# A change to a kernel

A Trainium2 kernel in raw Bass. Each change is traced through the code before it is run; then its result is given, and at the end why.

## The inputs

From the reference program:

~~~python
kernel_name = 'mk_adj_preln_d2_adj_256_6cda51'
~~~

The reference program's inputs, by name, type and shape:

~~~text
x: float32 [8, 2048, 256]
adj: int32 [2048, 2048]
L0_gnn_Wq: float32 [256, 256]
L0_gnn_bq: float32 [256]
L0_gnn_Wk: float32 [256, 256]
L0_gnn_bk: float32 [256]
L0_gnn_Wv: float32 [256, 256]
L0_gnn_bv: float32 [256]
L0_gnn_Wo: float32 [256, 256]
L0_gnn_bo: float32 [256]
L0_gnn_gamma: float32 [256]
L0_gnn_beta: float32 [256]
L1_gnn_W: float32 [256, 256]
L1_gnn_a: float32 [512, 1]
~~~

## The kernel

This version passes the check below. Parts that the changes do not touch are left out, as marked.

~~~python
from contextlib import ExitStack
import concourse.bass as bass
from concourse import mybir
F32 = mybir.dt.float32
F16 = mybir.dt.float16
BF16 = mybir.dt.bfloat16
U8 = mybir.dt.uint8
I32 = mybir.dt.int32
ALU = mybir.AluOpType
ACT = mybir.ActivationFunctionType
AX_X = mybir.AxisListType.X
RMAX = bass.bass_isa.ReduceOp.max
P = 128
# ... lines 14 to 17 left out
SLOPE = 0.2
R_CAP = 100.0
CREDIT = 16
def gnn_two_layers(nc, x, adj_t, wq_t, bq, wk_t, bk, wv_t, bv, wo_t, bo, gamma, beta, w1, a1, out):
    B, N, F = x.shape
    G = 512
    T = G // P
    NG = N // G
    NB = N // P
# ... lines 27 to 29 left out
    PAIRS = HEADS // 2
    CHUNK = 256
    CH = N // CHUNK
    CB = CHUNK // P
    SLOTS = CH * PAIRS
# ... lines 35 to 37 left out
    PROJ = 6
    W1C = F + 2
    TURNS = 7
    HC = F + 1
    kq_d = nc.dram_tensor("kq_scratch", (B + 1, 4, F, N), F16, kind="Internal").ap()
    x1_d = nc.dram_tensor("x1_scratch", (B, N, F), F32, kind="Internal").ap()
    s1_d = nc.dram_tensor("s1_scratch", (B, NB, P), F32, kind="Internal").ap()
# ... lines 45 to 47 left out
    with ExitStack() as ctx:
        def sb(name, shape, dt):
            return ctx.enter_context(nc.sbuf_tensor(name, shape, dt))
        def pb(name, shape):
            return ctx.enter_context(nc.psum_tensor(name, shape, F32))
        def sem(name):
            return ctx.enter_context(nc.semaphore(name))
# ... lines 55 to 69 left out
        ks = sb("ks", [P, HEADS, N], F16)
        v = sb("v", [P, NB, F], F32)
        h2 = sb("h2", [P, NB, HC], F32)
# ... lines 73 to 79 stand in the diff
        lim_h = limits[:, :, :, :].rearrange("p i c n -> p i (c n)")
        ht = [t.rearrange("p a n -> p (a n)").bitcast(F16).rearrange("p (s n) -> p s n", s=2)
              for t in (lim_h[:, 0:1, :], nums[:, 6:8, :])]
        qs = sb("qs", [P, 2, HEADS, G], F16)
        probs = sb("probs", [P, 4, CB * G], F32)
        kq_s = [t.rearrange("p a n -> p (a n)").bitcast(F16).rearrange("p (i k n) -> p i k n", i=4, k=KB)
                for t in (lim_h[:, 1:3, :], probs[:, 0:2, :], lim_h[:, 1:3, :], nums[:, 12:16, :])]
        presum = sb("presum", [P, 4, G], F32)
        den_s = sb("den_s", [P, G], F32)
        den_r = sb("den_r", [P, HEADS * CHH * G // P], F32)
        inv_b = sb("inv_b", [P, PAIRS, CHH, G], F32)
        acc = sb("acc", [P, PAIRS, G], F32)
        ctx_t = sb("ctx_t", [P, PAIRS, G], F32)
        tg = sb("tg", [P, T, F], F32)
        xbg = sb("xbg", [P, T, F], F32)
# ... lines 95 to 101 stand in the diff
        s2m = sb("s2m", [P, NB], F32)
        b12 = sb("b12", [P, 2, NB], F32)
        hs, hs_r = (x1g[:, :, :].rearrange("p t f -> p (t f)")[:, i * HC:(i + 1) * HC] for i in range(2))
        hs3 = sb("hs3", [P, 3, HC], BF16)
# ... lines 106 to 108 left out
        rvec = probs[:, 2:4, :].rearrange("p a n -> p (a n)")
        prob1 = probs[:, 0:2, :].rearrange("p a (c n) -> p (a c) n", c=CB)
        scaled = presum
        ps_s = [pb(f"ps_s{i}", [P, CB * G]) for i in range(2)]
        ps_n = [pb(f"ps_n{i}", [P, G]) for i in range(2)]
        ps_d = pb("ps_d", [P, G])
        ps_x = pb("ps_x", [P, G])
        kq_ps = [ps_n[0][:, :], ps_n[1][:, :], ps_s[1][:, 0:G], ps_s[1][:, G:2 * G]]
# ... lines 117 to 128 left out
        var_a = sem("var_a")
        inv_a = sem("inv_a")
        stats_a = sem("stats_a")
        h_ready = sem("h_ready")
# ... lines 133 to 167 left out
        x1_out = sem("x1_out")
        var_u = sem("var_u")
        inv_u = sem("inv_u")
        stats_u = sem("stats_u")
        h1_ready = sem("h1_ready")
        h1t_hi = sem("h1t_hi")
        s1_turned = sem("s1_turned")
        s1_taken = sem("s1_taken")
        s1_out = sem("s1_out")
        s2_max = sem("s2_max")
# ... lines 178 to 184 stand in the diff
        scaled_ready = sem("scaled_ready")
        prob1_ready = sem("prob1_ready")
# ... lines 187 to 191 left out
        chain_a, chain_t, chain_u, chain_d, chain_s = (sem(f"chain_{x}") for x in "atuds")
        counted = [
            chain_a, chain_t, chain_u, chain_d, chain_s, *x_in, var_a, inv_a, stats_a, h_ready,
# ... lines 195 to 208 stand in the diff
        DIVIDE_SECOND = dict(zip(range(3, 7), (halfs_slots(1)[i:i + 2] for i in range(0, HALF, 2))))
        def hold(eng):
            eng.nop(nofuse=True)
        wst = [xg[0][:, 0:KB, :], xg[1][:, 0:KB, :]]
# ... lines 213 to 216 left out
        def _(sp):
# ... lines 218 to 238 left out
            def load_x(b, g, gi):
                if g >= 2:
                    sp.wait_ge(h_ready, gi - 1 + CREDIT)
                sp.dma_start(xg[g % 2], rows(x, b, g)).then_inc(x_in[g % 2], 16)
            def store_projected(b, g, gi):
                sp.wait_ge(kq_ready, 4 * gi + 4 + CREDIT)
                sp.dma_start(kq_d[b, :, :, bass.ds(g * G, G)].rearrange("i (k p) n -> p (i k) n", p=P),
                             kq_s[g][:, :, :, :].rearrange("p i k n -> p (i k) n")).then_inc(kq_out[min(g, 1)], 16)
# ... lines 247 to 255 left out
            def store_x1(b, g, gi):
                sp.wait_ge(x1_ready, gi + 1 + CREDIT)
                sp.dma_start(rows(x1_d, b, g), x1g[:, :, :]).then_inc(x1_out, 16)
            def spread(b, g, gi, half):
# ... lines 260 to 271 left out
                sp.wait_ge(normed, SLOTS * gi + HALF * half + CREDIT)
                hold(sp)
                sp.wait_ge(inv_out, 16 * (hg_i + 1) + CREDIT)
                for h in range(HEADS):
                    sp.dma_start(inv_b[h % 2 * DH:(h % 2 + 1) * DH, h // 2, :, :],
                                 inv_d[b, g, half, rows_h * h:rows_h * (h + 1), :]
                                 .rearrange("r n -> (r n)").rearrange("(a c n) -> a c n", a=1, c=CHH)
                                 .to_broadcast([DH, CHH, G])).then_inc(inv_in[h // 2], 16)
# ... lines 280 to 282 left out
            def finish_projection(b, n, g0):
                store_projected(b, NG - 1, g0 + NG - 1)
                sp.wait_ge(kq_out[0], 16 * n + CREDIT)
                hold(sp)
                sp.wait_ge(kq_out[1], 16 * (NG - 1) * n + CREDIT)
                hold(sp)
                for part in range(2):
                    sp.dma_start(ks[part * DH:(part + 1) * DH, :, :],
# ... lines 291 to 300 stand in the diff
                hold(sp)
                spread(b, 0, NG * b, 0)
# ... lines 303 to 311 left out
                gl = NG * b + NG - 1
                g0 = NG * b + NG
                nb = (b + 1) % B
                load_tail(b, NG - 1, gl)
                sp.wait_ge(normed, SLOTS * gl + HALF + CREDIT)
                hold(sp)
                load_x(nb, 0, g0)
                load_x(nb, 1, g0 + 1)
                spread(b, NG - 1, gl, 1)
                load_x(nb, 2, g0 + 2)
                store_projected(b + 1, 0, g0)
                load_x(nb, 3, g0 + 3)
                store_projected(b + 1, 1, g0 + 1)
                store_x1(b, NG - 1, gl)
                store_projected(b + 1, 2, g0 + 2)
                sp.wait_ge(s1_taken, b + 1 + CREDIT)
                sp.dma_start(s1_d[b, :, :], s1t[:, :]).then_inc(s1_out, 16)
# ... lines 329 to 335 stand in the diff
                    sp.wait_ge(out_ready, 4 * gi + CREDIT)
                    sp.dma_start(x1t[:, :, :], rows(x1_d, b, g)).then_inc(x1_in, 16)
                    store_out(b, g, gi)
            sp.wait_ge(out_done, 16 * NG * B + CREDIT)
        def work_views(work):
            return (work[:, 0:6 * T].rearrange("p (t s) -> p t s", t=T), work[:, 6 * T:8 * T].rearrange("p (t s) -> p t s", t=T),
                    work[:, 8 * T:9 * T], work[:, 9 * T:10 * T], work[:, 10 * T:11 * T])
        def variances(dve, src, work, done, chain, n):
            st, mv, var, _, _ = work_views(work)
            for t in range(T):
                last = nc.vector.bn_stats(st[:, t, :], src[:, t, :])
            last.then_inc(chain, 1)
            dve.wait_ge(chain, n + 1 + CREDIT)
            hold(dve)
            for t in range(T):
                last = nc.vector.bn_aggr(mv[:, t, :], st[:, t:t + 1, :])
            last.then_inc(chain, 1)
            dve.wait_ge(chain, n + 2 + CREDIT)
            nc.vector.tensor_scalar(var, mv[:, :, 1], EPS, None, ALU.add).then_inc(done, 1)
        def inverse_deviations(work, inv, done):
            var = work_views(work)[2]
            nc.gpsimd.tensor_tensor(inv, var, minus_half[:, :], ALU.pow).then_inc(done, 1)
        def shifts(work, inv, shift, done):
            mv = work_views(work)[1]
            nc.vector.scalar_tensor_tensor(out=shift, in0=mv[:, :, 0], scalar=-1.0, in1=inv,
                                           op0=ALU.mult, op1=ALU.mult).then_inc(done, 1)
        def norm_args(inv, shift, t):
            return dict(scale=inv[:, t:t + 1], bias=shift[:, t:t + 1])
        @block.gpsimd
        def _(pool):
# ... lines 366 to 370 left out
            nc.gpsimd.memset(h2[:, :, F:HC], 1.0).then_inc(pool_set, 1)
            pool.wait_ge(const_in, 16 * 9)
            pool.wait_ge(setup_done, 1)
            def deviations_a(gi, g):
# ... lines 375 to 414 stand in the diff
        @block.vector
        def _(dve):
# ... lines 417 to 426 left out
            for i in range(4):
# ... lines 428 to 444 left out
                nc.vector.tensor_tensor(dst[:, 1, :, :], src, dst[:, 0, :, :], ALU.subtract).then_inc(step, 1)
                dve.wait_ge(step, steps[0])
                dve.sem_inc(wst_used, 1)
            for c in range(NB):
# ... lines 449 to 454 left out
            dve.wait_ge(count_done, NB)
            for i in range(2):
                last = nc.vector.tensor_scalar(no_nb[:, i * CB * G:(i + 1) * CB * G], ps_s[i][:, :], 0.5, None, ALU.is_lt)
                if i == 1:
# ... lines 459 to 470 stand in the diff
            def project(gi, g, i):
                if i < 4:
                    dve.wait_ge(kq_hi, 4 * gi + i + 1 + CREDIT)
                    w, k = 1 - i // 2, i % 2
                    nc.vector.scalar_tensor_tensor(
                        out=kq_s[g][:, 2 * (i // 2) + 1, k, :], in0=kq_ps[i], scalar=bias_qk[:, w, k:k + 1],
                        in1=kq_s[g][:, 2 * (i // 2), k, :], op0=ALU.add, op1=ALU.subtract).then_inc(kq_ready, 1)
                    return
                dve.wait_ge(proj_ready, PROJ * gi + i + 1 + CREDIT)
                for t in range(2):
                    last = nc.vector.tensor_tensor(v[:, T * g + 2 * (i - 4) + t, :], ps_d[:, t * F:(t + 1) * F],
                                                   bv_b[:, :], ALU.add)
                last.then_inc(v_ready, 1)
            def bound(gi, u):
# ... lines 485 to 488 left out
                dve.wait_ge(num_ready, SLOTS * gi + u // 2 - 1 + CREDIT)
# ... lines 490 to 493 left out
            def invert(gi, half):
                dve.wait_ge(den_in, 64 * (2 * gi + half + 1) + CREDIT)
                nc.vector.reciprocal(den_r[:, :], den_r[:, :]).then_inc(inv_ready, 1)
            def divide(gi, slots):
                for s in slots:
                    c, p = s // PAIRS, s % PAIRS
                    dve.wait_ge(inv_in[p], 32 * (2 * gi + c // CHH + 1) + CREDIT)
                    dve.wait_ge(num_taken, SLOTS * gi + s + 1 + CREDIT)
# ... lines 502 to 504 left out
                for s in slots:
                    c, p = s // PAIRS, s % PAIRS
                    n = (halfs_slots(0) + halfs_slots(1)).index(s)
                    dve.wait_ge(divided, SLOTS * gi + n + 1 + CREDIT)
                    dve.wait_ge(normed, SLOTS * gi + n + CREDIT)
# ... lines 510 to 513 left out
                    nc.vector.tensor_tensor(dst[:, p, :], acc[:, p, :], nums[:, s, :], ALU.add).then_inc(normed, 1)
            def tail_add(gi, a):
                if a == 0:
                    dve.wait_ge(residual_ready, gi + 1 + CREDIT)
                dve.wait_ge(tail_mm, TURNS * gi + a + 1 + CREDIT)
                nc.vector.tensor_tensor(tg[:, 2 * a:2 * a + 2, :],
                                        ps_x[:, :].rearrange("p (t f) -> p t f", t=2),
                                        tg[:, 2 * a:2 * a + 2, :], ALU.add).then_inc(tail_taken, 1)
            def tail_var(gi):
                dve.wait_ge(tail_taken, TURNS * gi + 2 + CREDIT)
                variances(dve, tg, lt, var_t, chain_t, 2 * gi)
            def tail_x1(gi):
                dve.wait_ge(inv_t, gi + 1 + CREDIT)
                dve.wait_ge(x1_out, 16 * gi + CREDIT)
                _, mv, _, inv, _ = work_views(lt)
                for t in range(T):
                    last = nc.vector.scalar_tensor_tensor(out=tg[:, t, :], in0=tg[:, t, :], scalar=mv[:, t, 0:1],
                                                          in1=gamma_b[:, :], op0=ALU.subtract, op1=ALU.mult)
                last.then_inc(centred, 1)
                dve.wait_ge(centred, gi + 1 + CREDIT)
                for t in range(T):
# ... lines 535 to 542 stand in the diff
                    .then_inc(tail_taken, 1)
            def attend(gi, start, prev, more):
# ... lines 545 to 547 left out
                for s in range(SLOTS):
                    if prev:
                        finish_early(gi - 1, s)
                    if s + 1 < SLOTS:
# ... lines 552 to 556 left out
                    if prev:
                        finish_step(gi - 1, s)
                    if s == HALF:
# ... lines 560 to 580 stand in the diff
                    dve.wait_ge(agg_ready, T * gi + CREDIT)
                else:
                    dve.wait_ge(prob1_used, (NB - 1) * gi + (mb - 2 if mb < 3 else mb - 3) + CREDIT)
                nc.vector.scalar_tensor_tensor(
                    out=prob1[:, mb % 4, :], in0=scaled[:, mb % 4, :], scalar=b12[:, 1, mb:mb + 1],
                    in1=mask[:, mb, bass.ds(self_g[0] * G, G)], op0=ALU.max, op1=ALU.mult).then_inc(prob1_ready, 1)
            self_g = [0]
            def emit(gi):
                dve.wait_ge(x1_in, 16 * (gi + 1) + CREDIT)
                dve.wait_ge(out_done, 16 * gi + CREDIT)
                for t in range(T):
                    dve.wait_ge(agg_ready, T * gi + t + 1 + CREDIT)
                    dve.wait_ge(out_ready, T * gi + t + CREDIT)
                    nc.vector.reciprocal(rden[:, t:t + 1], acc1[t][:, F:HC]).then_inc(chain_d, 1)
                    dve.wait_ge(chain_d, T * gi + t + 1 + CREDIT)
# ... lines 596 to 649 stand in the diff
                        aggregate(NG * b + g, mb)
                        if mb == 2:
                            emit(NG * b + g - 1)
# ... lines 653 to 664 stand in the diff
            def project(gi, g, i, n):
                if i >= 4:
                    return
                act.wait_ge(proj_ready, PROJ * gi + i + 1 + CREDIT)
                if g == 2 and i == 0:
                    act.wait_ge(kq_out[0], 16 * n + CREDIT)
                w, k = 1 - i // 2, i % 2
                nc.scalar.activation(kq_s[g][:, 2 * (i // 2), k, :], kq_ps[i], ACT.Identity,
                                     bias=bias_qk[:, w, k:k + 1]).then_inc(kq_hi, 1)
            def exp(gi, u):
                act.wait_ge(scores_ready, UNITS * gi + u + 1 + CREDIT)
                nc.scalar.activation(ps_s[u % 2][:, :], ps_s[u % 2][:, :], ACT.Exp, scale=DH ** -0.5).then_inc(exp_ready, 1)
            def take_num(gi, s):
                act.wait_ge(num_ready, SLOTS * gi + s + 1 + CREDIT)
                act.wait_ge(normed, SLOTS * gi - (HALF if s < HALF else 0) + CREDIT)
# ... lines 680 to 684 left out
            def take_kept(gi, g):
                act.wait_ge(tail_h, gi + CREDIT)
                hold(act)
                nc.scalar.copy(kept_t[:, :].unsqueeze(1), kept[:, bass.ds(g, 1), :]).then_inc(kept_ready, 1)
            def renew_h(gi):
                act.wait_ge(tail_in, 16 * (gi + 1) + CREDIT)
                act.wait_ge(kept_ready, gi + 1 + CREDIT)
                act.wait_ge(tail_mm, TURNS * (gi - 1) + 4 + CREDIT)
                for t in range(T):
                    last = nc.scalar.activation(tg[:, t, :], xbg[:, t, :], ACT.Relu, **norm_args(kept_t[:, 0:T], kept_t[:, T:2 * T], t))
                last.then_inc(tail_h, 1)
            def rectify(gi):
                act.wait_ge(stats_u, gi + 1 + CREDIT)
                for t in range(T):
                    last = nc.scalar.activation(tg[:, t, :], x1g[:, t, :], ACT.Relu,
                                                **norm_args(*work_views(lt)[3:5], t))
                last.then_inc(h1_ready, 1)
            def tail_high(gi, k):
                act.wait_ge(tail_mm, TURNS * gi + 3 + k + CREDIT)
                nc.scalar.copy(h1t[:, 0, k, :], ps_x[:, :]).then_inc(h1t_hi, 1)
            def take_features(gi, g, a):
                act.wait_ge(tail_mm, TURNS * gi + 5 + a + CREDIT)
                hold(act)
                nc.scalar.copy(h2[:, bass.ds(T * g + 2 * a, 2), 0:F], ps_x[:, :].rearrange("p (t f) -> p t f", t=2))\
                    .then_inc(tail_taken, 1)
            def take_s(gi, g):
                act.wait_ge(tail_mm, TURNS * gi + 7 + CREDIT)
                hold(act)
                nc.scalar.copy(s12[:, :, bass.ds(T * g, T)], ps_x[:, 0:2 * T].rearrange("p (t c) -> p c t", c=2))\
                    .then_inc(tail_taken, 1)
            def tail_early(gi, g, s):
                if s == 15:
                    take_features(gi, g, 1)
            def tail_step(gi, g, s):
                if s == 0:
                    take_kept(gi, g)
                if s == 2:
                    renew_h(gi)
                if s == 11:
                    rectify(gi)
                if s in (12, 13):
                    tail_high(gi, s - 12)
                if s == 14:
                    take_features(gi, g, 0)
                if s == 15:
                    take_s(gi, g)
            def expand(gi, g, c):
                act.wait_ge(probs_ready, UNITS * gi + (HEADS * (c - 2) if c >= 3 else (-HEADS, 0, -2 * HEADS)[c]) + CREDIT)
                hold(act)
                nc.scalar.activation(limit[c % 3][:, :, :], mask[:, CB * c:CB * c + CB, bass.ds(g * G, G)],
                                     ACT.Identity, scale=EXP_HI - EXP_LO, bias=exp_lo[:, :]).then_inc(limit_ready, 1)
            def attend(gi, g, start, prev, more):
# ... lines 737 to 741 left out
                for s in range(SLOTS):
# ... lines 743 to 753 left out
                    if s == SLOTS - 1:
# ... lines 755 to 760 left out
                    if prev:
                        tail_step(gi - 1, g - 1, s)
            def scale(gi, g, mb):
                act.wait_ge(prob1_ready, NB * gi + max(mb - 3, 0) + CREDIT)
# ... lines 765 to 779 stand in the diff
                hold(act)
                attend(NG * b, 0, True, False, True)
                with act.Fori(1, NG - 1) as g:
# ... lines 783 to 802 stand in the diff
        @block.tensor
        def _(pe):
            PARTS = ((0, 0), (0, 1), (1, 0))
            pe.wait_ge(step, 1)
            for c in range(NB):
                pe.wait_ge(mask_bf_ready, c + 1)
                for g in range(NG):
                    mm = nc.tensor.matmul(ps_s[g // 2][:, G * (g % 2):G * (g % 2) + G], ones_bf[:, :],
                                          mask_bf[c % 2][:, 0:N][:, g * G:(g + 1) * G],
                                          start=(c == 0), stop=(c == NB - 1))
# ... lines 813 to 819 stand in the diff
                    pe.wait_ge(probs_ready, UNITS * gi + CREDIT)
                for k in range(KB):
                    for t in range(T):
                        mm = nc.tensor.transpose(ps_s[0][:, k * G + t * P:k * G + (t + 1) * P],
                                                 hg[:, t, k * P:(k + 1) * P], ident[:, :])
                mm.then_inc(h_turned, 1)
            def project(gi, g, i):
                h = ht[g % 2]
                if i == 0:
                    pe.wait_ge(ht_ready, gi + 1 + CREDIT)
                    if g == 0:
                        pe.wait_ge(num_taken, SLOTS * gi + CREDIT)
                if i < 4:
# ... lines 833 to 835 left out
                    for k in range(KB):
                        for a, c in PARTS:
                            mm = nc.tensor.matmul(kq_ps[i], w[:, a, k, fb * P:(fb + 1) * P], h[:, c, k * G:(k + 1) * G],
# ... lines 839 to 845 left out
                for t in range(2):
                    n = 0
                    for k in range(KB):
                        for a, c in PARTS:
                            at = k * G + (2 * (i - 4) + t) * P
                            mm = nc.tensor.matmul(ps_d[:, t * F:(t + 1) * F], h[:, a, at:at + P], wqkv[2][:, c, k, :],
# ... lines 852 to 860 stand in the diff
                    pe.wait_ge(q_in[h // 2], 64 * (gi + 1) + CREDIT)
                pe.wait_ge(probs_ready, UNITS * gi + u - 1 + CREDIT)
                for cb in range(CB):
                    for part in range(2):
                        mm = nc.tensor.matmul(ps_s[u % 2][:, cb * G:(cb + 1) * G],
# ... lines 866 to 868 left out
            def context(gi, s):
                c, p = s // PAIRS, s % PAIRS
                pe.wait_ge(probs_ready, UNITS * gi + 2 * s + 2 + CREDIT)
                pe.wait_ge(num_taken, SLOTS * gi + s - 1 + CREDIT)
# ... lines 873 to 888 left out
            def tail_out(gi, a):
                if a == 0:
                    pe.wait_ge(normed, SLOTS * (gi + 1) + CREDIT)
                pe.wait_ge(tail_taken, TURNS * gi + a + CREDIT)
                for t in range(2):
                    for k in range(KB):
                        at = (2 * a + t) * P
                        mm = nc.tensor.matmul(ps_x[:, t * F:(t + 1) * F], ctx_t[:, k, at:at + P], wo[:, k, :],
                                              start=(k == 0), stop=(k == KB - 1))
                mm.then_inc(tail_mm, 1)
            def tail_turn(gi, k):
                if k == 0:
                    pe.wait_ge(h1_ready, gi + 1 + CREDIT)
                pe.wait_ge(tail_taken, TURNS * gi + 2 + k + CREDIT)
                for t in range(T):
                    mm = nc.tensor.transpose(ps_x[:, t * P:(t + 1) * P], tg[:, t, k * P:(k + 1) * P], ident[:, :])
                mm.then_inc(tail_mm, 1)
# ... lines 906 to 913 left out
            def tail_features(gi, a):
                pe.wait_ge(tail_taken, TURNS * gi + 4 + a + CREDIT)
                for t in range(2):
                    mm = project_1(ps_x[:, t * F:(t + 1) * F], 2 * a + t, slice(0, F))
                mm.then_inc(tail_mm, 1)
            def tail_s(gi):
                pe.wait_ge(tail_taken, TURNS * gi + 6 + CREDIT)
                for t in range(T):
# ... lines 922 to 932 stand in the diff
                    tail_features(gi, 0)
                if s == 15:
                    tail_s(gi)
            def attend(gi, start, prev, more):
# ... lines 937 to 939 left out
                for s in range(SLOTS):
                    if s + 1 < SLOTS:
# ... lines 942 to 946 left out
                    if prev:
                        tail_early(gi - 1, s)
                    context(gi, s)
                    if s % PAIRS == PAIRS - 1:
                        denominator(gi, s // PAIRS)
# ... lines 952 to 976 stand in the diff
                pe.wait_ge(out_ready, T * NG * b + CREDIT)
                pe.wait_ge(ks_in, 32 * (b + 1) + CREDIT)
                attend(NG * b, True, False, True)
                with pe.Fori(1, NG - 1) as g:
# ... lines 981 to 1000 stand in the diff
    import concourse.bacc as bacc
# ... lines 1002 to 1005 left out
    B, N, F = p["x"].shape
# ... lines 1007 to 1022 left out
~~~

## The check

Each version is built for the chip and then run in the instruction-level simulator with its race detector on. The run must end, and the outputs must be finite and agree with the reference within bounds. A version can fail by a data race, a semaphore race, a deadlock, NaN or inf, wrong values, a read of memory that it has not written, or a refusal by the build. The simulator fills memory that was never written with NaN and refuses most reads of bytes that still belong to an earlier tile. The race detector takes semaphore waits and drains, with what follows from them, as order. Queue order serves between TensorE's matmuls and transposes, except in the row-tile case below; on another engine it does not order a compute instruction's write after an earlier compute instruction's read, whatever the distance. It also counts as data races, when nothing orders them, two engines on one PSUM bank and 32-partition quadrant, reads included; two matmuls from different row tiles of one tiling mode into one bank and quadrant; and two Pool instructions in which different Q7 cores both read or both write the same 16 partitions, the cores being counted from each operand's start partition. A wait on an engine's compute instruction covers its earlier compute instructions. Most reads of SBUF or PSUM bytes last written under another tensor's name are refused, padding included.

## Change 1, to the kernel above

~~~diff
--- before.py
+++ after.py
@@ -73,7 +73,7 @@
         nums = sb("nums", [P, SLOTS, G], F32)
         xg = [nums[:, 2 * i:2 * i + 2, :].rearrange("p a (t f) -> p (a t) f", f=F) for i in range(2)]
         hg = nums[:, 4:6, :].rearrange("p a (t f) -> p (a t) f", f=F)
-        ln = sb("ln", [P, 16 * T], F32)
+        ln = [sb(f"ln{i}", [P, 11 * T], F32) for i in range(2)]
         kept = sb("kept", [P, NG, 2 * T], F32)
         limits = sb("limits", [P, 3, CB, G], F32)
         limit = [limits[:, i, :, :] for i in range(3)]
@@ -95,7 +95,7 @@
         x1g = sb("x1g", [P, T, F], F32)
         h1t = sb("h1t", [P, 2, KB, G], F16)
         s12 = sb("s12", [P, 2, NB], F32)
-        lt = sb("lt", [P, 16 * T], F32)
+        lt = sb("lt", [P, 11 * T], F32)
         kept_t = sb("kept_t", [P, 2 * T], F32)
         mx = sb("mx", [P, 2], F32)
         s1t = sb("s1t", [NB, P], F32)
@@ -178,7 +178,7 @@
         s2_all = sem("s2_all")
         s2m_ready = sem("s2m_ready")
         b12_ready = sem("b12_ready")
-        s1_in = sem("s1_in")
+        s1_in = [sem(f"s1_in{i}") for i in range(2)]
         s1_cap = sem("s1_cap")
         r_ready = sem("r_ready")
         hs_ready = sem("hs_ready")
@@ -195,14 +195,22 @@
             h_turned, ht_hi, ht_ready, proj_ready, kq_hi, kq_ready, *kq_out, v_ready, ks_in, *q_in, limit_ready,
             scores_ready, exp_ready, probs_ready, presum_ready, num_ready, num_taken, den_sum, den_taken, den_in, inv_ready, inv_out, *inv_in,
             divided, normed, tail_in, kept_ready, tail_h, residual_ready, tail_mm, tail_taken, var_t, inv_t, centred, x1_ready, x1_out, var_u, inv_u,
-            stats_u, h1_ready, h1t_hi, s1_turned, s1_taken, s1_out, s2_max, s2_all, s2m_ready, b12_ready, s1_in, s1_cap, r_ready,
+            stats_u, h1_ready, h1t_hi, s1_turned, s1_taken, s1_out, s2_max, s2_all, s2m_ready, b12_ready, *s1_in, s1_cap, r_ready,
             hs_ready, scaled_ready, prob1_ready, prob1_used, agg_ready, x1_in, out_ready, out_done,
         ]
         block = ctx.enter_context(nc.Block())
-        PREPARE = (0, 1, 8, 10)
-        MADE = (0, 3, 3, 2, 1, 2, 1, 0, 0, 2, 2, 2, 1, 2, 1, 1)
-        def made_at(s):
-            return range(sum(MADE[:s]), sum(MADE[:s + 1]))
+        BETWEEN = [
+            (w.rstrip("0123456789"), int(w[len(w.rstrip("0123456789")):] or 0)) for w in (
+                "stats0 stats1 shift0 invert norm0 turn0 shift1 high0 norm1 low0 make0 make1 turn1 take0 high1 "
+                "make2 take1 low1 make3 take2 residual make4 take3 stats2 take4 make5 divide0 take5 make6 make7 "
+                "shift2 norm2 divide1 take6 make8 turn2 take7 make9 high2 divide2 take8 low2 make10 take9 divide3 "
+                "take10 make11 out0 stats3 take11 add0 out1 shift3 norm3 make12 make13 add1 var take12 turn3 take13 "
+                "high3 make14 make15 x_new take14 take15 low3 var_u make16 take16 make17 shift_u take17 rectify make18 "
+                "make19 turn_h0 low_h0 turn_h1 take18 take19 low_h1 make20 features0 take20 make21 take_f0 "
+                "features1 take21 take_f1 s take_s").split()]
+        PROJECT = [x for x in BETWEEN if x[0] in ("stats", "shift", "norm", "turn", "high", "low", "make", "take")]
+        LATE = [(w, n) for n in range(sum(w == "make" for w, _ in BETWEEN), NG * PROJ) for w in ("make", "take")]
+        R_PARTS = ((0, G), (G, N))
         def halfs_slots(half):
             return [HALF * half + PAIRS * c + p for p in range(PAIRS) for c in range(CHH)]
         DIVIDE_FIRST = dict(zip(range(11, SLOTS), (halfs_slots(0)[i:j] for i, j in ((0, 1), (1, 3), (3, 5), (5, 7), (7, 8)))))
@@ -291,10 +299,13 @@
                                  kq_d[b, part, :, :].rearrange("(h d) n -> d h n", d=DH)).then_inc(ks_in, 16)
                 for pair in range(PAIRS):
                     load_q(b, 0, pair)
-            for g in range(NG):
-                load_x(0, g, g)
-                if g >= 1:
-                    store_projected(0, g - 1, g - 1)
+            load_x(0, 0, 0)
+            load_x(0, 1, 1)
+            load_x(0, 2, 2)
+            store_projected(0, 0, 0)
+            load_x(0, 3, 3)
+            store_projected(0, 1, 1)
+            store_projected(0, 2, 2)
             finish_projection(0, 1, 0)
             with sp.Fori(0, B) as b:
                 sp.wait_ge(out_done, 16 * NG * b + CREDIT)
@@ -329,7 +340,9 @@
                 sp.wait_ge(s1_out, 16 * (b + 1) + CREDIT)
                 sp.wait_ge(x1_out, 16 * (NG * b + NG) + CREDIT)
                 hold(sp)
-                sp.dma_start(rvec, s1_d[b, :, :].rearrange("m p -> (m p)").rearrange("(a n) -> a n", a=1).to_broadcast([P, N])).then_inc(s1_in, 16)
+                for i, (at, to) in enumerate(R_PARTS):
+                    sp.dma_start(rvec[:, at:to], s1_d[b, at // P:to // P, :].rearrange("m p -> (m p)")
+                                 .rearrange("(a n) -> a n", a=1).to_broadcast([P, to - at])).then_inc(s1_in[i], 16)
                 finish_projection(b + 1, b + 2, g0)
                 with sp.Fori(0, NG) as g:
                     gi = NG * b + g
@@ -375,40 +388,43 @@
                 pool.wait_ge(var_a, gi + 1 + CREDIT)
                 pool.wait_ge(pool_set, 3)
                 pool.wait_ge(kept_ready, gi - NG + 1 + CREDIT)
-                inverse_deviations(ln, kept[:, g, 0:T], inv_a)
+                inverse_deviations(ln[g % 2], kept[:, g, 0:T], inv_a)
             def tail_step(gi, s):
-                if s == 3:
+                if s == RESIDUAL:
                     pool.wait_ge(tail_h, gi + 1 + CREDIT)
                     for t in range(T):
                         nc.gpsimd.tensor_tensor(tg[:, t, :], tg[:, t, :], bo_b[:, :], ALU.add)
                     for t in range(T):
                         last = nc.gpsimd.tensor_tensor(xbg[:, t, :], xbg[:, t, :], beta_b[:, :], ALU.add)
                     last.then_inc(residual_ready, 1)
-                if s == 9:
+                if s == VAR_T:
                     pool.wait_ge(var_t, gi + 1 + CREDIT)
                     inverse_deviations(lt, work_views(lt)[3], inv_t)
-                if s == 10:
+                if s == VAR_U:
                     pool.wait_ge(var_u, gi + 1 + CREDIT)
                     inverse_deviations(lt, work_views(lt)[3], inv_u)
+            RESIDUAL, VAR_T, VAR_U = 3, 9, 11
             def attend(gi, g, tail):
                 for s in range(SLOTS):
+                    if tail:
+                        tail_step(gi - 1, s)
                     for u in (2 * s, 2 * s + 1):
                         pool.wait_ge(probs_ready, UNITS * gi + u + 1 + CREDIT)
                         pool.wait_ge(den_sum, CH * gi + s // PAIRS + CREDIT)
                         nc.gpsimd.tensor_tensor(presum[:, u % 4, :], probs[:, u % 4, 0:G],
                                                 probs[:, u % 4, G:2 * G], ALU.add).then_inc(presum_ready, 1)
-                    if tail:
-                        tail_step(gi - 1, s)
-            for g in range(NG):
-                deviations_a(g, g)
+            for task, g in PROJECT:
+                if task == "stats":
+                    deviations_a(g, g)
             with pool.Fori(0, B) as b:
                 attend(NG * b, 0, False)
                 with pool.Fori(1, NG) as g:
                     attend(NG * b + g, g, True)
-                for s in range(SLOTS):
-                    tail_step(NG * b + NG - 1, s)
-                    if s in PREPARE:
-                        deviations_a(NG * b + NG + PREPARE.index(s), PREPARE.index(s))
+                for task, n in BETWEEN:
+                    if task == "stats":
+                        deviations_a(NG * b + NG + n, n)
+                    if task in ("residual", "var", "var_u"):
+                        tail_step(NG * b + NG - 1, dict(residual=RESIDUAL, var=VAR_T, var_u=VAR_U)[task])
                 pool.wait_ge(s2_max, b + 1 + CREDIT)
                 hold(pool)
                 nc.gpsimd.partition_all_reduce(mx[:, 1:2], mx[:, 0:1], P, RMAX).then_inc(s2_all, 1)
@@ -459,12 +475,15 @@
                     last.then_inc(setup_done, 1)
                 else:
                     link(last)
-            def prepare(gi, g, xi):
+            def stats(gi, g, xi):
                 dve.wait_ge(x_in[g % 2], 16 * xi + CREDIT)
-                dve.wait_ge(h_ready, gi + CREDIT)
-                variances(dve, xg[g % 2], ln, var_a, chain_a, 2 * gi)
+                dve.wait_ge(inv_a, gi - 1 + CREDIT)
+                dve.wait_ge(stats_a, gi - 1 + CREDIT)
+                variances(dve, xg[g % 2], ln[g % 2], var_a, chain_a, 2 * gi)
+            def shift(gi, g):
                 dve.wait_ge(inv_a, gi + 1 + CREDIT)
-                shifts(ln, kept[:, g, 0:T], kept[:, g, T:2 * T], stats_a)
+                shifts(ln[g % 2], kept[:, g, 0:T], kept[:, g, T:2 * T], stats_a)
+            def low(gi, g):
                 dve.wait_ge(ht_hi, gi + 1 + CREDIT)
                 nc.vector.tensor_tensor(ht[g % 2][:, 1, :], ps_s[0][:, :], ht[g % 2][:, 0, :], ALU.subtract)\
                     .then_inc(ht_ready, 1)
@@ -535,8 +554,12 @@
                     last = nc.vector.scalar_tensor_tensor(out=x1g[:, t, :], in0=tg[:, t, :], scalar=inv[:, t:t + 1],
                                                           in1=xbg[:, t, :], op0=ALU.mult, op1=ALU.add)
                 last.then_inc(x1_ready, 1)
+            def tail_var_u(gi):
                 dve.wait_ge(x1_ready, gi + 1 + CREDIT)
                 variances(dve, x1g, lt, var_u, chain_u, 2 * gi)
+            def tail_shift(gi):
+                dve.wait_ge(inv_u, gi + 1 + CREDIT)
+                shifts(lt, *work_views(lt)[3:5], stats_u)
             def tail_low(gi, k):
                 dve.wait_ge(h1t_hi, KB * gi + k + 1 + CREDIT)
                 nc.vector.tensor_tensor(h1t[:, 1, k, :], ps_x[:, :], h1t[:, 0, k, :], ALU.subtract)\
@@ -560,21 +583,24 @@
                         invert(gi, 0)
                     divide(gi, DIVIDE_FIRST.get(s, ()))
             def finish_early(gi, s):
-                if s in (8, 9):
-                    tail_add(gi, s - 8)
+                if s == 8:
+                    tail_add(gi, 1)
                 if s in (13, 14):
                     tail_low(gi, s - 13)
             def finish_step(gi, s):
                 if s == 0:
                     invert(gi, 1)
                 divide(gi, DIVIDE_SECOND.get(s, ()))
+                if s == 7:
+                    tail_add(gi, 0)
+                if s == 8:
+                    tail_var(gi)
                 if s == 9:
-                    tail_var(gi)
+                    tail_x1(gi)
                 if s == 10:
-                    tail_x1(gi)
+                    tail_var_u(gi)
                 if s == 11:
-                    dve.wait_ge(inv_u, gi + 1 + CREDIT)
-                    shifts(lt, *work_views(lt)[3:5], stats_u)
+                    tail_shift(gi)
             def aggregate(gi, mb):
                 dve.wait_ge(scaled_ready, NB * gi + mb + 1 + CREDIT)
                 if mb == 3:
@@ -596,54 +622,73 @@
                     nc.vector.scalar_tensor_tensor(out=og[:, t, :], in0=acc1[t][:, 0:F], scalar=rden[:, t:t + 1],
                                                    in1=x1t[:, t, :], op0=ALU.mult, op1=ALU.add).then_inc(out_ready, 1)
             S_LINKS = 5
-            def prepare_next(g0, b, g):
-                prepare(g0 + g, g, NG // 2 * b + g // 2 + 1)
-            def projections(g0, js):
-                for j in js:
-                    project(g0 + j // PROJ, j // PROJ, j % PROJ)
-            prepare_next(0, 0, 0)
-            for g in range(NG):
-                if g + 1 < NG:
-                    prepare_next(0, 0, g + 1)
-                projections(0, range(PROJ * g, PROJ * (g + 1)))
+            def task_a(g0, b, task, n):
+                if task == "stats":
+                    stats(g0 + n, n, NG // 2 * b + n // 2 + 1)
+                if task == "shift":
+                    shift(g0 + n, n)
+                if task == "low":
+                    low(g0 + n, n)
+                if task == "take":
+                    project(g0 + n // PROJ, n // PROJ, n % PROJ)
+            for task, n in PROJECT + LATE:
+                task_a(0, 0, task, n)
             with dve.Fori(0, B) as b:
                 attend(NG * b, True, False, True)
                 with dve.Fori(1, NG - 1) as g:
                     attend(NG * b + g, False, True, True)
                 gl = NG * b + NG - 1
                 attend(gl, False, True, False)
-                for s in range(SLOTS):
-                    finish_early(gl, s)
-                    finish_step(gl, s)
-                    if s in PREPARE:
-                        prepare_next(gl + 1, b + 1, PREPARE.index(s))
-                    projections(gl + 1, made_at(s))
+                for task, n in BETWEEN:
+                    task_a(gl + 1, b + 1, task, n)
+                    if task == "invert":
+                        invert(gl, 1)
+                    if task == "divide":
+                        divide(gl, halfs_slots(1)[2 * n:2 * n + 2])
+                    if task == "add":
+                        tail_add(gl, n)
+                    if task == "var":
+                        tail_var(gl)
+                    if task == "x_new":
+                        tail_x1(gl)
+                    if task == "var_u":
+                        tail_var_u(gl)
+                    if task == "shift_u":
+                        tail_shift(gl)
+                    if task == "low_h":
+                        tail_low(gl, n)
                 dve.wait_ge(tail_taken, TURNS * (gl + 1) + CREDIT)
                 nc.vector.tensor_reduce(mx[:, 0:1], s12[:, 1, :], AX_X, ALU.max).then_inc(s2_max, 1)
+                dve.wait_ge(s1_turned, b + 1 + CREDIT)
+                dve.wait_ge(s1_out, 16 * b + CREDIT)
+                nc.vector.tensor_copy(s1t[:, :], ps_x[0:NB, 0:P]).then_inc(s1_taken, 1)
+                for task, n in LATE:
+                    task_a(gl + 1, b + 1, task, n)
+                dve.wait_ge(s2_all, b + 1 + CREDIT)
+                nc.vector.tensor_scalar(s2m[:, :], s12[:, 1, :], mx[:, 1:2], None, ALU.subtract).then_inc(s2m_ready, 1)
+                for i, (at, to) in enumerate(R_PARTS):
+                    dve.wait_ge(s1_in[i], 16 * (b + 1) + CREDIT)
+                    nc.vector.tensor_scalar(rvec[:, at:to], rvec[:, at:to], mx[:, 1:2], R_CAP, ALU.add, ALU.min)\
+                        .then_inc(s1_cap, 1)
                 n = [0]
                 def link_b(ins):
                     n[0] += 1
                     ins.then_inc(chain_s, 1)
                     dve.wait_ge(chain_s, S_LINKS * b + n[0] + CREDIT)
-                dve.wait_ge(s1_turned, b + 1 + CREDIT)
-                dve.wait_ge(s1_out, 16 * b + CREDIT)
-                nc.vector.tensor_copy(s1t[:, :], ps_x[0:NB, 0:P]).then_inc(s1_taken, 1)
-                projections(gl + 1, range(made_at(SLOTS - 1).stop, NG * PROJ))
-                dve.wait_ge(x1_out, 16 * NG * (b + 1) + CREDIT)
-                link_b(nc.vector.tensor_reduce(hs[:, :], h2[:, :, :].rearrange("p m f -> p f m"), AX_X, ALU.add))
-                link_b(nc.vector.tensor_copy(hs3[:, 0, :], hs[:, :]))
-                link_b(nc.vector.tensor_tensor(hs_r[:, :], hs[:, :], hs3[:, 0, :], ALU.subtract))
-                link_b(nc.vector.tensor_copy(hs3[:, 1, :], hs_r[:, :]))
-                link_b(nc.vector.tensor_tensor(hs[:, :], hs_r[:, :], hs3[:, 1, :], ALU.subtract))
-                nc.vector.tensor_copy(hs3[:, 2, :], hs[:, :]).then_inc(hs_ready, 1)
-                dve.wait_ge(s2_all, b + 1 + CREDIT)
-                nc.vector.tensor_scalar(s2m[:, :], s12[:, 1, :], mx[:, 1:2], None, ALU.subtract).then_inc(s2m_ready, 1)
-                dve.wait_ge(s1_in, 16 * (b + 1) + CREDIT)
-                nc.vector.tensor_scalar(rvec, rvec, mx[:, 1:2], R_CAP, ALU.add, ALU.min).then_inc(s1_cap, 1)
+                def sum_features():
+                    dve.wait_ge(x1_out, 16 * NG * (b + 1) + CREDIT)
+                    link_b(nc.vector.tensor_reduce(hs[:, :], h2[:, :, :].rearrange("p m f -> p f m"), AX_X, ALU.add))
+                    link_b(nc.vector.tensor_copy(hs3[:, 0, :], hs[:, :]))
+                    link_b(nc.vector.tensor_tensor(hs_r[:, :], hs[:, :], hs3[:, 0, :], ALU.subtract))
+                    link_b(nc.vector.tensor_copy(hs3[:, 1, :], hs_r[:, :]))
+                    link_b(nc.vector.tensor_tensor(hs[:, :], hs_r[:, :], hs3[:, 1, :], ALU.subtract))
+                    nc.vector.tensor_copy(hs3[:, 2, :], hs[:, :]).then_inc(hs_ready, 1)
                 dve.wait_ge(b12_ready, 2 * b + 2 + CREDIT)
                 self_g[0] = 0
                 for mb in range(NB):
                     aggregate(NG * b, mb)
+                    if mb == NB // 4:
+                        sum_features()
                 with dve.Fori(1, NG) as g:
                     self_g[0] = g
                     for mb in range(NB):
@@ -653,12 +698,13 @@
                 emit(gl)
         @block.scalar
         def _(act):
-            def prepare(gi, g):
+            def norm(gi, g):
                 act.wait_ge(stats_a, gi + 1 + CREDIT)
                 act.wait_ge(h_turned, gi + CREDIT)
                 for t in range(T):
                     last = nc.scalar.activation(hg[:, t, :], xg[g % 2][:, t, :], ACT.Relu, **norm_args(kept[:, g, 0:T], kept[:, g, T:2 * T], t))
                 last.then_inc(h_ready, 1)
+            def high(gi, g):
                 act.wait_ge(h_turned, gi + 1 + CREDIT)
                 act.wait_ge(proj_ready, PROJ * (gi - 1) + CREDIT)
                 nc.scalar.copy(ht[g % 2][:, 0, :], ps_s[0][:, :]).then_inc(ht_hi, 1)
@@ -765,15 +811,16 @@
                 hold(act)
                 nc.scalar.activation(scaled[:, mb % 4, :], rvec[:, bass.ds(g * G, G)], ACT.Copy,
                                      scale=b12[:, 0, mb:mb + 1]).then_inc(scaled_ready, 1)
-            def projections(g0, js, n):
-                for j in js:
-                    project(g0 + j // PROJ, j // PROJ, j % PROJ, n)
+            def task_a(g0, b, task, n):
+                if task == "norm":
+                    norm(g0 + n, n)
+                if task == "high":
+                    high(g0 + n, n)
+                if task == "take":
+                    project(g0 + n // PROJ, n // PROJ, n % PROJ, b + 1)
             act.wait_ge(setup_done, 1)
-            prepare(0, 0)
-            for g in range(NG):
-                if g + 1 < NG:
-                    prepare(g + 1, g + 1)
-                projections(0, range(PROJ * g, PROJ * (g + 1)), 1)
+            for task, n in PROJECT + LATE:
+                task_a(0, 0, task, n)
             with act.Fori(0, B) as b:
                 act.wait_ge(kq_out[0], 16 * (b + 1) + CREDIT)
                 act.wait_ge(kq_out[1], 16 * (NG - 1) * (b + 1) + CREDIT)
@@ -783,20 +830,29 @@
                     attend(NG * b + g, g, False, True, True)
                 gl = NG * b + NG - 1
                 attend(gl, NG - 1, False, True, False)
-                for s in range(SLOTS):
-                    tail_early(gl, NG - 1, s)
-                    tail_step(gl, NG - 1, s)
-                    if s in PREPARE:
-                        prepare(gl + 1 + PREPARE.index(s), PREPARE.index(s))
-                    projections(gl + 1, made_at(s), b + 2)
-                projections(gl + 1, range(made_at(SLOTS - 1).stop, NG * PROJ), b + 2)
+                for task, n in BETWEEN:
+                    task_a(gl + 1, b + 1, task, n)
+                    if task == "residual":
+                        take_kept(gl, NG - 1)
+                        renew_h(gl)
+                    if task == "rectify":
+                        rectify(gl)
+                    if task == "turn_h":
+                        tail_high(gl, n)
+                    if task == "take_f":
+                        take_features(gl, NG - 1, n)
+                    if task == "take_s":
+                        take_s(gl, NG - 1)
+                for task, n in LATE:
+                    task_a(gl + 1, b + 1, task, n)
                 act.wait_ge(s2m_ready, b + 1 + CREDIT)
                 nc.scalar.activation(b12[:, 0, :], s2m[:, :], ACT.Exp).then_inc(b12_ready, 1)
                 nc.scalar.activation(b12[:, 1, :], s2m[:, :], ACT.Exp, scale=SLOPE).then_inc(b12_ready, 1)
-                act.wait_ge(s1_cap, b + 1 + CREDIT)
-                nc.scalar.activation(rvec, rvec, ACT.Exp, scale=1.0 - SLOPE).then_inc(r_ready, 1)
+                for i, (at, to) in enumerate(R_PARTS):
+                    act.wait_ge(s1_cap, 2 * b + i + 1 + CREDIT)
+                    nc.scalar.activation(rvec[:, at:to], rvec[:, at:to], ACT.Exp, scale=1.0 - SLOPE).then_inc(r_ready, 1)
                 act.wait_ge(b12_ready, 2 * b + 2 + CREDIT)
-                act.wait_ge(r_ready, b + 1 + CREDIT)
+                act.wait_ge(r_ready, 2 * b + 2 + CREDIT)
                 with act.Fori(0, NG) as g:
                     for mb in range(NB):
                         scale(NG * b + g, g, mb)
@@ -813,7 +869,7 @@
                 mm.then_inc(count_done, 1)
             pe.wait_ge(pool_set, 3)
             pe.wait_ge(setup_done, 1)
-            def prepare(gi, g):
+            def turn(gi, g):
                 pe.wait_ge(h_ready, gi + 1 + CREDIT)
                 pe.wait_ge(ht_ready, gi + CREDIT)
                 if g == 0:
@@ -852,9 +908,11 @@
                                                   start=(n == 0), stop=(n == 3 * KB - 1))
                             n += 1
                 mm.then_inc(proj_ready, 1)
-            def projections(g0, js):
-                for j in js:
-                    project(g0 + j // PROJ, j // PROJ, j % PROJ)
+            def task_a(g0, task, n):
+                if task == "turn":
+                    turn(g0 + n, n)
+                if task == "make":
+                    project(g0 + n // PROJ, n // PROJ, n % PROJ)
             def score(gi, u):
                 h, c = u % HEADS, u // HEADS
                 if c == 0 and h % 2 == 0:
@@ -922,11 +980,13 @@
                     mm = project_1(ps_x[:, 2 * t:2 * t + 2], t, slice(F, W1C))
                 mm.then_inc(tail_mm, 1)
             def tail_early(gi, s):
+                if s == 7:
+                    tail_out(gi, 0)
                 if s == 15:
                     tail_features(gi, 1)
             def tail_step(gi, s):
-                if s in (7, 8):
-                    tail_out(gi, s - 7)
+                if s == 7:
+                    tail_out(gi, 1)
                 if s in (12, 13):
                     tail_turn(gi, s - 12)
                 if s == 14:
@@ -952,25 +1012,22 @@
                     if prev:
                         tail_step(gi - 1, s)
             def aggregate(gi, g, mb):
-                if mb == 0:
-                    for t in range(T):
+                pe.wait_ge(prob1_ready, NB * gi + mb + 1 + CREDIT)
+                for t in range(T):
+                    if mb == 0:
                         pe.wait_ge(out_ready, T * (gi - 1) + t + 1 + CREDIT)
+                    if mb == NB - 1:
                         for i in range(3):
                             nc.tensor.matmul(acc1[t], no_nb[:, bass.ds(g * G + t * P, P)], hs3[:, i, :],
-                                             start=(i == 0), stop=False)
-                pe.wait_ge(prob1_ready, NB * gi + mb + 1 + CREDIT)
-                for t in range(T):
+                                             start=False, stop=False)
                     mm = nc.tensor.matmul(acc1[t], prob1[:, mb % 4, t * P:(t + 1) * P], h2[:, mb, :],
-                                          start=False, stop=(mb == NB - 1))
+                                          start=(mb == 0), stop=(mb == NB - 1))
                     if mb == NB - 1:
                         mm.then_inc(agg_ready, 1)
                     elif t == T - 1:
                         mm.then_inc(prob1_used, 1)
-            prepare(0, 0)
-            for g in range(NG):
-                if g + 1 < NG:
-                    prepare(g + 1, g + 1)
-                projections(0, range(PROJ * g, PROJ * (g + 1)))
+            for task, n in PROJECT + LATE:
+                task_a(0, task, n)
             with pe.Fori(0, B) as b:
                 pe.wait_ge(v_ready, 2 * (NG * b + NG) + CREDIT)
                 pe.wait_ge(kq_ready, 4 * (NG * b + NG) + CREDIT)
@@ -981,20 +1038,27 @@
                     attend(NG * b + g, False, True, True)
                 gl = NG * b + NG - 1
                 attend(gl, False, True, False)
-                for s in range(SLOTS):
-                    tail_early(gl, s)
-                    tail_step(gl, s)
-                    if s in PREPARE:
-                        prepare(gl + 1 + PREPARE.index(s), PREPARE.index(s))
-                    projections(gl + 1, made_at(s))
+                for task, n in BETWEEN:
+                    task_a(gl + 1, task, n)
+                    if task == "out":
+                        tail_out(gl, n)
+                    if task == "turn_h":
+                        tail_turn(gl, n)
+                    if task == "features":
+                        tail_features(gl, n)
+                    if task == "s":
+                        tail_s(gl)
                 pe.wait_ge(tail_taken, TURNS * (gl + 1) + CREDIT)
                 nc.tensor.transpose(ps_x[0:NB, 0:P], s12[:, 0, :], ident[:, :]).then_inc(s1_turned, 1)
-                projections(gl + 1, range(made_at(SLOTS - 1).stop, NG * PROJ))
+                for task, n in LATE:
+                    task_a(gl + 1, task, n)
                 pe.wait_ge(kq_ready, 4 * (gl + 1 + NG) + CREDIT)
-                pe.wait_ge(hs_ready, b + 1 + CREDIT)
                 hold(pe)
                 with pe.Fori(0, NG) as g:
                     for mb in range(NB):
+                        if mb == NB - 1:
+                            pe.wait_ge(hs_ready, b + 1 + CREDIT)
+                            hold(pe)
                         aggregate(NG * b + g, g, mb)
 def kernel(**inputs):
     import numpy as np
~~~

### Trace

1. Hunks in order.
- `ln` becomes two tensors of 11*T columns; `lt` shrinks to 11*T.
- `s1_in` becomes two semaphores, and `counted` follows.
- `PREPARE`/`MADE` give way to the lists `BETWEEN`, `PROJECT`, `LATE` and `R_PARTS`.
- SP prologue: loads and stores reordered. The `rvec` DMA is split at column 512.
- Pool: `tail_step` now precedes the presums, and the between-phase follows the list.
- DVE: `prepare` splits into `stats`, `shift`, `low`; `tail_x1` splits off `tail_var_u`. Tail adds move to steps 7/8, `sum_features` goes after mb 4, and the `rvec` cap is done in two parts.
- ACT: `norm`/`high` split, list order, `rvec` Exp in two parts.
- PE: `turn`, list order, both `tail_out` in step 7, and the `no_nb` matmuls move to the last mb of each `acc1` group.

2. Sizes. `work_views` reaches 11*T, so both new widths are exact. Old columns: 64+64. New: 44*3 = 132, so 16 bytes of growth before padding. One semaphore is added.

3. List contents. `BETWEEN` names make0..21 and take0..21 once each. The shapes suggest F=256, G=512, T=4, PAIRS=2 and SLOTS=16, with NG=4 if N=2048. PROJ*NG = 24, so `LATE` is make22, take22, make23, take23. `rstrip` leaves "var_u", "shift_u" and "s" whole, and "turn_h0" gives ("turn_h", 0). No task is lost.

4. Can `ln[g % 2]` be overwritten while in use? `stats(gi)` waits `inv_a >= gi-1` and `stats_a >= gi-1`, so Pool and `shift` are done with gi-2, the previous user of that half. For gi=0 the wait is 15, below the credit of 16. In `variances`, `chain_a` at 2*gi+1 and 2*gi+2 still matches, since the stats tasks run 0,1,2,3. Closed.

5. `kept`: Pool for n=3 waits `kept_ready >= gl+1`, which is `take_kept(gl)` at "residual". "stats3" stands after "residual" on ACT and Pool alike. For n=2 it waits for gl, met inside the last attend. `xg`: `load_x` waits `h_ready >= gi-1`, and `norm` waits `stats_a`, which covers the earlier bn_stats reads.

6. Projection order, a deadlock question. Dependences by list position: norm1 needs turn0, turn1 needs low0, high2 needs makes 0..5, high3 needs makes 0..11. make6 needs low1, make12 low2, make18 low3. Each stands earlier. `ps_d` is shared by make4/make5: the list has take4 before make5, take10 before make11, take16 before make17, take22 before make23. make6, make12 and make18 follow take5, take11 and take17. The waits in the middle of PE `project` are left out; this order meets either plausible count.

7. SP against the list. The order is load 0, load 1, spread, load 2 (norm0), store 0 (take3), load 3 (norm1), store 1 (take9), `store_x1` (x_new), store 2 (take15). stats2 needs load 2, which needs norm0 and the spread with "invert"; both precede stats2. stats3 needs store 0 to have been issued, hence take3, also earlier. take12 overwrites the bytes of `kq_s[0]`: ACT waits `kq_out[0]` at 16*n with n = b+2 in the loop and 1 in the prologue, both right. The prologue store/load order gives no cycle either.

8. Overlays. `kq_s[3]` is `nums[12:16]`. take18 follows `proj_ready` for make18, and PE ran out0 before it after waiting `normed >= SLOTS*(gl+1)`. So the divides are finished. Does `prob1` over `kq_s[1]` lose the store's completion? DVE first waits `s1_in`, whose DMAs follow SP's `x1_out` wait. Moving DVE's own `x1_out` wait therefore takes no ordering away from the first `prob1` write. No printed wait on `kq_out[1]` stands before that write, on this path or the old one; the `x1_out` DMA was issued later by the same SP. The Trainium skill's DMA page calls such completion not FIFO on silicon, so this rests on the checker's treatment, which the diff does not alter.

9. Tail in attend. DVE's second divides run at s=3..6. PE at s=7 has issued scores 16,17, then waits `normed` in `tail_out(0)`. DVE reaches s=6 with bounds up to unit 15, needing `num_ready` 6, so context(7) is not required. `tail_out(1)` waits `tail_taken` +1, given by DVE `finish_step(7)`. That needs unit 17 with `num_ready` 7, contexts 0..6, all issued. `tail_add(1)` follows at DVE s=8, then `tail_var` waits +2. No cycle.

10. Pool moved earlier. At s=3 it waits `tail_h` with units 0..5 summed. ACT's s=2 step needs exponentials up to about unit 7, whose score needs `probs_ready` 6, so units 6,7 of presum are not needed. At s=9 it waits `var_t` with units 0..17 summed; DVE s=8 bounds 18,19 reuse the slots of 14,15. DVE s=9 wants `inv_t`, and its bounds 20,21 reuse 16,17, done. At s=11 it waits `var_u` from DVE s=10, whose bounds reuse 18,19; DVE s=11 reuses 20,21, summed at s=10. All close, though by a step's margin.

11. `lt` reuse: `tail_var_u` rewrites st/mv/var after the `centred`, `inv_t` and `x1_ready` waits. `inv_u` writes inv after `var_u`, so the x1 read is over.

12. `tail_taken` in the list: add0, add1, low_h0, low_h1, take_f0, take_f1, take_s = 7. turn_h1 waits +3 after low_h0, and features1 waits +5 after take_f0. Positions agree.

13. `rvec` parts: columns 0:512 from `s1_d` rows 0:4, 512:2048 from 4:16. Each has its own `s1_in`. `s1_cap` counts 2b+1, 2b+2, and ACT waits `r_ready` 2b+2 before `scale`. `mx[:, 1:2]` is next written after `s2_max`, later in DVE order than the cap.

14. Aggregation. `acc1[t]` is 257 fp32 wide, so two cannot share a 512-element bank. `start=(mb == 0)` clears only its own bank; the three `no_nb` matmuls at mb 15 add, and the `prob1` matmul after them stops. The first write waits `prob1_ready`, after DVE's LATE takes and s1t copy, so earlier reads of those banks are past. For later g, mb 0 waits `out_ready` per t, and DVE emits after mb 2; those three `prob1` writes need only the previous group's uses.

15. `hs3`: PE waits `hs_ready >= b+1` plus hold at mb 15. DVE fills it after aggregate(4), and PE needs only `prob1` until then. The write follows DVE's `agg_ready` waits of the previous batch. `hs` over `x1g` still waits `x1_out`, and ACT's reads passed through `tail_taken`. `link_b` is still used five times, matching `S_LINKS`.

16. Every traced suspicion closes. The riskiest new access is PE's early start on `acc1` at mb 0 without `hs_ready`, closed by `pe.wait_ge(prob1_ready, NB * gi + mb + 1 + CREDIT)` and the `out_ready` waits. Unprinted waits in PE `project` leave some doubt. The forecast is a pass.

Verdict before the run: it passes the check (chance of passing: 85 in 100).

### Result

The version passed the check.

## Why change 1 passed

A near version deadlocked:

~~~text
DeadlockException: Deadlock detected!
simulate(): machine quiescent with 38 timeline(s) still parked — deadlock:
  core 0 I-1165: parked on SemWait { wait: SyncWait { sync_type: semaphore, id: 157, ant_name: Some("var_u"), wait_mode: sem_ge_reg, wait_value: None, wait_reg: Some("Pool_tmp_1137") }, receive_overhead_ns: 35 }
  core 0 I-3042: parked on SemWait { wait: SyncWait { sync_type: semaphore, id: 155, ant_name: Some("x1_ready"), wait_mode: sem_ge_reg, wait_value: None, wait_reg: Some("DVE_tmp_2771") }, receive_overhead_ns: 7 }
[cut]
~~~

From that version to this one:

~~~diff
--- before.py
+++ after.py
@@ -206,5 +206,5 @@
                 "shift2 norm2 divide1 take6 make8 turn2 take7 make9 high2 divide2 take8 low2 make10 take9 divide3 "
                 "take10 make11 out0 stats3 take11 add0 out1 shift3 norm3 make12 make13 add1 var take12 turn3 take13 "
-                "high3 make14 make15 x1 take14 take15 low3 var_u make16 take16 make17 shift_u take17 rectify make18 "
+                "high3 make14 make15 x_new take14 take15 low3 var_u make16 take16 make17 shift_u take17 rectify make18 "
                 "make19 turn_h0 low_h0 turn_h1 take18 take19 low_h1 make20 features0 take20 make21 take_f0 "
                 "features1 take21 take_f1 s take_s").split()]
@@ -650,5 +650,5 @@
                     if task == "var":
                         tail_var(gl)
-                    if task == "x1":
+                    if task == "x_new":
                         tail_x1(gl)
                     if task == "var_u":
~~~

The code decides this. `BETWEEN` strips trailing digits from each word, and each compute engine compares the remaining name with literals. The weak place is a word whose own name ends in a digit. `x_new` ends in a letter, so it parses to `("x_new", 0)` and `if task == "x_new":` calls `tail_x1(gl)`. That call issues the operations ending in `.then_inc(x1_ready, 1)` before `var_u` reaches `tail_var_u`.

In the near version the word was `x1`. It parsed to `("x", 1)`, so `if task == "x1":` never held and `tail_x1` was not issued for the last group. The builder had nothing to object to. `tail_var_u` then waited for `x1_ready >= gi + 1 + CREDIT`, which no remaining instruction could supply. This is DVE's I-3042, parked on `x1_ready`. Pool's I-1165 is parked on `var_u`, which DVE increments only after that wait. The groups inside `attend` were safe, because there `finish_step` calls `tail_x1` by `s == 9`, not by a parsed name.

The rest holds because every producer stands at or before its consumer's word in the one list all four compute engines follow, and SP's loads and stores fit that order. The early `acc1` start is guarded by `prob1_ready` and `out_ready`, with `hs_ready` awaited before the `no_nb` matmuls at the last `mb`.

The trace in hindsight. The forecast was right. Step 3 decided it: it ran `rstrip` on "var_u", "shift_u", "s" and "turn_h0" and concluded "No task is lost". That is true, but it did not put `x_new`, the word at issue, through the parse; step 7 merely used it as the producer for `store_x1`.

Step 3 inferred sizes that depend on left-out lines, and step 6 covered the unprinted waits in PE `project`. Step 8 left the completion of the `kq_s[1]` store before `prob1` to the checker's treatment. The pass settles these doubts for the simulator only; the chip was not run.

To carry over. When straight-line calls become a list of parsed task names, put every word through the parser and match it with a branch on each engine that must act. A name ending in a digit can drop its producer silently and leave only the waits.
